# A change to a kernel

A Trainium2 kernel in Tile for eight cores. Each change is traced through the code before it is run; then its result is given, and at the end why.

## The inputs

From the reference program:

~~~python
kernel_name = 'mk_hybrid_d1_jaxref_r4_0f8b5d'
~~~

The reference program's inputs, by name, type and shape, before any split over the cores:

~~~text
L0_attn_a_x: bfloat16 [1, 2048, 512]
L0_attn_a_q_kernel: bfloat16 [512, 512]
L0_attn_a_k_kernel: bfloat16 [512, 128]
L0_attn_a_v_kernel: bfloat16 [512, 128]
L0_attn_a_out_kernel: bfloat16 [512, 512]
L0_attn_b_W_in: bfloat16 [512, 2096]
L0_attn_b_conv_w: bfloat16 [1056, 4]
L0_attn_b_conv_b: bfloat16 [1056]
L0_attn_b_A_log: bfloat16 [16]
L0_attn_b_D_skip: bfloat16 [16]
L0_attn_b_dt_bias: bfloat16 [16]
L0_attn_b_norm_w: bfloat16 [1024]
L0_attn_b_W_out: bfloat16 [1024, 512]
L0_ffn_gate_w: bfloat16 [1408, 512]
L0_ffn_up_w: bfloat16 [1408, 512]
L0_ffn_down_w: bfloat16 [512, 1408]
L0_ffn_gate_s: bfloat16 [1408]
L0_ffn_up_s: bfloat16 [1408]
L0_ffn_down_s: bfloat16 [512]
~~~

## The kernel

This version passes the check below. Parts that the changes do not touch are left out, as marked.

~~~python
import numpy as np
import concourse.bass as bass
from concourse import mybir
BF = mybir.dt.bfloat16
F32 = mybir.dt.float32
I32 = mybir.dt.int32
AF = mybir.ActivationFunctionType
ALU = mybir.AluOpType
AX = mybir.AxisListType
ALLCORES = ("core_a", "core_b", "hbm")
GRP = [list(range(8))]
NI = 11
def input_shard_spec():
    return {"L0_attn_a_x": (None, ALLCORES, None)}
def _tables():
    import ml_dtypes
    p = np.arange(128)
    ident = np.eye(128)
    t1 = (p[:, None] > p[None, :]).astype(np.float32)
    t2 = (p[:, None] <= p[None, :]).astype(np.float32)
    bd = ((p[:, None] // 16) == (np.arange(512)[None, :] // 64)).astype(np.float32)
    ones = np.ones((128, 128))
# ... lines 23 to 29 left out
    rope = np.concatenate([cos, sin], 1).astype(ml_dtypes.bfloat16)
# ... lines 31 to 38 left out
def kernel(tc, ins, outs):
    nc = tc.nc
    V, S, T, G = nc.vector, nc.scalar, nc.tensor, nc.gpsimd
# ... lines 42 to 49 left out
    with ExitStack() as es:
        P = es.enter_context(tc.sbuf_pool(name="pp", bufs=1))
        W = es.enter_context(tc.sbuf_pool(name="ww", bufs=2))
        def pt(shape, dt, name):
            return P.tile(shape, dt, name=name)
        def wt(shape, dt, name, bufs=None):
            return W.tile(shape, dt, name=name, tag=name, **({} if bufs is None else {"bufs": bufs}))
        P0P = tc.sbuf_pool(name="p0s", bufs=1)
        P0 = P0P.__enter__()
        def w0(shape, dt, name):
            return P0.tile(shape, dt, name=name, tag=name, bufs=2)
        def p0t(shape, dt, name):
            return P0.tile(shape, dt, name=name)
        S.preload_act_table_set("natural_log_exp_and_others")
        xt = pt([128, 2, 512], BF, "xt")
        xv = x_d[0].rearrange("(n p) c -> p n c", p=128)
        nc.sync.dma_start(out=xt[:, 0, :], in_=xv[:, 0, :])
        nc.scalar.dma_start(out=xt[:, 1, :], in_=xv[:, 1, :])
        cst = pt([128, 1024], BF, "cst")
        nc.scalar.dma_start(out=cst[:], in_=const_d[:, :])
# ... lines 70 to 73 left out
        bdm = cst[:, 512:1024]
        wqkv = p0t([128, 4, 768], BF, "wqkv")
        nc.sync.dma_start(out=wqkv[:, :, 512:640], in_=ins["L0_attn_a_k_kernel"].rearrange("(k p) n -> p k n", p=128))
        nc.scalar.dma_start(out=wqkv[:, :, 640:768], in_=ins["L0_attn_a_v_kernel"].rearrange("(k p) n -> p k n", p=128))
        rope = pt([128, 2, 64], BF, "rope")
        nc.sync.dma_start(out=rope[:], in_=rope_d[bass.ds(pid * 256, 256), :].rearrange("(n p) c -> p n c", p=128))
        nc.sync.dma_start(out=wqkv[:, :, 0:512], in_=ins["L0_attn_a_q_kernel"].rearrange("(k p) n -> p k n", p=128))
        x1 = pt([128, 2, 512], F32, "x1")
        x2 = pt([128, 2, 512], F32, "x2")
# ... lines 83 to 102 left out
        with nc.allow_non_contiguous_dma(reason="small parameter loads"):
# ... lines 104 to 112 left out
            nc.sync.dma_start(out=cw[:], in_=ins["L0_attn_b_conv_w"][0:1024, :].rearrange("(k p) w -> p k w", p=128))
            nc.sync.dma_start(out=cwB[:], in_=ins["L0_attn_b_conv_w"][1024:1040, :].unsqueeze(0).to_broadcast([8, 16, 4]))
            nc.sync.dma_start(out=cwC[:], in_=ins["L0_attn_b_conv_w"][1040:1056, :].unsqueeze(0).to_broadcast([8, 16, 4]))
            nc.sync.dma_start(out=cbr[:], in_=ins["L0_attn_b_conv_b"].rearrange("(o c) -> o c", o=1))
            nc.sync.dma_start(out=dtb[:], in_=ins["L0_attn_b_dt_bias"].rearrange("(o c) -> o c", o=1))
            nc.sync.dma_start(
                out=alog[:], in_=ins["L0_attn_b_A_log"].rearrange("(o c) -> o c", o=1).to_broadcast([128, 16])
            )
            for e in range(2):
                nc.sync.dma_start(
                    out=dsk[64 * e : 64 * e + 64, :],
                    in_=ins["L0_attn_b_D_skip"].rearrange("(k e) -> e k", e=2)[e : e + 1, :].to_broadcast([64, 8]),
                )
            nc.sync.dma_start(out=nw[:], in_=ins["L0_attn_b_norm_w"].rearrange("(k p) -> p k", p=128))
        eps = pt([128, 2], F32, "eps")
        V.memset(eps[:, 0:1], 1e-5)
        V.memset(eps[:, 1:2], 1e-6)
        def rsq_act(var, n, scale, eps_col, name):
            l = wt([128, n], F32, name + "_l")
            S.activation(l[:], var, AF.Ln, bias=eps[:, eps_col : eps_col + 1], scale=scale)
            r = wt([128, n], F32, name + "_r")
            S.activation(r[:], l[:], AF.Exp, scale=-0.5)
            return r
        def rsq_newton(var, eps_v, name):
            v = wt([128, 1], F32, name + "_v")
            V.tensor_scalar(v[:], var, eps_v, None, op0=ALU.add)
            yi = wt([128, 1], I32, name + "_i")
            V.tensor_scalar(yi[:], v[:].bitcast(I32), 1, None, op0=ALU.logical_shift_right)
            y = wt([128, 1], F32, name + "_y0")
            V.tensor_scalar(y[:].bitcast(I32), yi[:], -1, 1597463007, op0=ALU.mult, op1=ALU.add)
            hv = wt([128, 1], F32, name + "_hv")
            V.tensor_scalar(hv[:], v[:], -0.5, None, op0=ALU.mult)
            for it in range(3):
                a = wt([128, 1], F32, f"{name}_a{it}")
# ... lines 147 to 149 left out
                y = y2
            return y
        def layernorm_gen(src, dst, bank, fast=False, wait=0):
            st = wt([128, 6], F32, "bst")
            V.bn_stats(st[:], src)
            mv = wt([128, 2], F32, "bmv")
            V.bn_aggr(mv[:], st[:])
            if fast:
                r = rsq_act(mv[:, 1:2], 1, 1.0, 0, "lnr")
            else:
                r = rsq_newton(mv[:, 1:2], 1e-5, "lnn")
            xn = wt([128, 512], BF, "xn")
            V.tensor_scalar(xn[:], src, mv[:, 0:1], r[:], op0=ALU.subtract, op1=ALU.mult)
            for _ in range(wait):
                yield
            tp = bank(BF)
            for k in range(4):
                T.transpose(tp[:, 128 * k : 128 * k + 128], xn[:, 128 * k : 128 * k + 128], ident)
            V.tensor_copy(dst, tp[:, 0:512].rearrange("p (k t) -> p k t", k=4))
        def layernorm_T(src, dst, bank, fast=False):
            for _ in layernorm_gen(src, dst, bank, fast):
                pass
        def rsq(var, scale, eps_col, name):
            return rsq_act(var, 1, scale, eps_col, name)
        KVW = 256 + 2 * 136
        send = p0t([128, KVW], BF, "send")
        vsend = send[:, 256:KVW].rearrange("p (c g d) -> p c g d", c=2, g=4)
        V.memset(send[:, 256:KVW], 1.0)
        kv = pt([128, 8, KVW], BF, "kv")
        qT = pt([128, 2, 2, 4, 128], BF, "qT")
        PS = tc.psum_pool(name="p0", bufs=1)
        ps0 = PS.__enter__()
        def p0bank(dt=F32):
            return ps0.tile([128, 512] if dt == F32 else [128, 1024], dt, name="b0" if dt == F32 else "b016", tag="b0", bufs=3)
        with tc.manual_schedule(engines={mybir.EngineType.PE, mybir.EngineType.Activation}):
            xnT1 = p0t([128, 2, 4, 128], BF, "xnT1")
            pk = ps0.tile([128, 2, 256], F32, name="pk")
            pq = [ps0.tile([128, 512], F32, name=f"pq{h}") for h in range(2)]
            for h in range(2):
                layernorm_T(xt[:, h, :], xnT1[:, h], p0bank, fast=True)
                for k in range(4):
                    T.matmul(pk[:, h, :], lhsT=xnT1[:, h, k, :], rhs=wqkv[:, k, 512:768], start=(k == 0), stop=(k == 3))
            ssk = pt([128, 2], F32, "ssk")
            ssq = pt([128, 2], F32, "ssq")
            def rope_apply(src, r, h, nh, nm):
                b = w0([128, nh, 2, 16], BF, "b" + nm)
                S.activation(b[:].rearrange("p a b c -> p (a b c)"), src, AF.Copy)
                rr = w0([128, 64], BF, "rr" + nm)
                V.tensor_scalar(rr[:], rope[:, h, :], r, None, op0=ALU.mult)
                a = w0([128, nh, 32], BF, "a" + nm)
                bb = w0([128, nh, 2, 16], BF, "bb" + nm)
                V.tensor_tensor(a[:], b[:].rearrange("p a b c -> p a (b c)"), rr[:, 0:32].unsqueeze(1).to_broadcast([128, nh, 32]), op=ALU.mult)
                for e in range(2):
                    sb = rr[:, 32 + 16 * e : 48 + 16 * e].unsqueeze(1).to_broadcast([128, nh, 16])
                    V.tensor_tensor(bb[:, :, e, :], b[:, :, 1 - e, :], sb, op=ALU.mult)
                return a, bb
            for h in range(2):
                sq = w0([128, 128], BF, "sqk")
                S.activation(sq[:], pk[:, h, 0:128], AF.Square, accum_out=ssk[:, h : h + 1])
            rk = rsq_act(ssk[:], 2, 1.0 / 128, 1, "rmsk")
            for k in range(4):
                T.matmul(pq[0][:], lhsT=xnT1[:, 0, k, :], rhs=wqkv[:, k, 0:512], start=(k == 0), stop=(k == 3))
            pkt = p0bank()
            kb = P0.tile([128, 2, 4, 2, 16], BF, name="kb")
            V.tensor_copy(kb[:].rearrange("p h g b c -> p h (g b c)"), pk[:, :, 0:128])
            kr = P0.tile([128, 2, 64], BF, name="kr")
            V.tensor_tensor(kr[:], rope[:], rk[:].unsqueeze(2).to_broadcast([128, 2, 64]), op=ALU.mult)
            ka = P0.tile([128, 2, 4, 32], BF, name="ka")
            kbb = P0.tile([128, 2, 4, 2, 16], BF, name="kbb")
            V.tensor_tensor(ka[:], kb[:].rearrange("p h g b c -> p h g (b c)"), kr[:, :, 0:32].unsqueeze(2).to_broadcast([128, 2, 4, 32]), op=ALU.mult)
            for e in range(2):
                V.tensor_tensor(kbb[:, :, :, e, :], kb[:, :, :, 1 - e, :], kr[:, :, 32 + 16 * e : 48 + 16 * e].unsqueeze(2).to_broadcast([128, 2, 4, 16]), op=ALU.mult)
            kf = P0.tile([128, 2, 128], BF, name="kf")
            V.tensor_tensor(kf[:].rearrange("p h c -> p (h c)"), ka[:].rearrange("p h g d -> p (h g d)"), kbb[:].rearrange("p h g b c -> p (h g b c)"), op=ALU.add)
            for h in range(2):
                S.activation(vsend[:, h, :, 0:32], pk[:, h, 128:256].rearrange("p (g d) -> p g d", g=4), AF.Copy)
                for u in range(2):
                    T.matmul(
                        pkt[64 * h : 64 * h + 64, 128 * u : 128 * u + 128],
                        lhsT=kf[:, h, 64 * u : 64 * u + 64],
                        rhs=ident,
                        start=True,
                        stop=True,
                        tile_position=(0, 64 * h),
                        skip_group_check=True,
                    )
            V.tensor_copy(send[:, 0:256], pkt[:, 0:256])
            with tc.collective(replica_groups=GRP, shared_outs=[kv[:]], sems=1) as cc:
                (rs,) = cc.sems
                inc = cc.remote_dma_broadcast_einops(kv[:], send[:], remote_sem=rs, repeat="R p c -> S p R c")
                cc.wait_inc(rs, inc, acquire=[kv[:]])
            with nc.allow_non_contiguous_dma(reason="weight loads"):
                for w_, src in (
                    (wo, ins["L0_attn_a_out_kernel"].rearrange("(k p) n -> p k n", p=128)),
                    (win, ins["L0_attn_b_W_in"].rearrange("(k p) n -> p k n", p=128)),
                    (wout, ins["L0_attn_b_W_out"].rearrange("(k p) n -> p k n", p=128)),
                ):
                    G.tensor_copy(w_[0:1, 0, 0:1], kv[0:1, 0, 0:1])
                    nc.sync.dma_start(out=w_[:], in_=src)
            for k in range(4):
                T.matmul(pq[1][:], lhsT=xnT1[:, 1, k, :], rhs=wqkv[:, k, 0:512], start=(k == 0), stop=(k == 3))
            for h in range(2):
                sq = w0([128, 512], BF, "sqq")
                S.activation(sq[:], pq[h][:], AF.Square, accum_out=ssq[:, h : h + 1])
            rq = rsq_act(ssq[:], 2, 1.0 / 512, 1, "rmsq")
            for h in range(2):
                a, bb = rope_apply(pq[h][:], rq[:, h : h + 1], h, 16, "q")
                f = w0([128, 2, 4, 2, 32], BF, "fq")
                for u in range(2):
                    V.tensor_tensor(
                        f[:, u].rearrange("p j e d -> p e j d"),
                        a[:].rearrange("p (u e j) d -> p u e j d", u=2, e=2)[:, u],
                        bb[:].rearrange("p (u e j) b c -> p u e j (b c)", u=2, e=2)[:, u],
                        op=ALU.add,
                    )
                for u in range(2):
                    pt_ = p0bank()
                    for j in range(4):
                        for c in range(2):
                            T.matmul(
                                pt_[64 * c : 64 * c + 64, 128 * j : 128 * j + 128],
                                lhsT=f[:, u, j].rearrange("p e d -> p (e d)"),
                                rhs=ident,
                                start=True,
                                stop=True,
                                tile_position=(0, 64 * c),
                                skip_group_check=True,
                            )
                    V.tensor_copy(qT[:, h, u].rearrange("p j t -> p (j t)"), pt_[:])
            S.preload_act_table_set("exp_and_others")
        f32s = pt([128, 64], F32, "f32s")
        def f32copy(off, src, n):
            V.tensor_copy(f32s[:, off : off + n], src)
            return f32s[:, off : off + n]
        PS.__exit__(None, None, None)
        P0P.__exit__(None, None, None)
        LATE = es.enter_context(tc.sbuf_pool(name="late", bufs=1, reuse_waits="tile"))
        def lt_(shape, dt, name):
            return LATE.tile(shape, dt, name=name)
        diag = lt_([128, 8, 4, 128], BF, "diag")
        wsend = diag[:].rearrange("p k w t -> p (k w t)")[:, 0:3072].rearrange("p (a n c) -> p a n c", a=2, n=3)
        WA = [pt([128, 8, 3, 512], BF, f"WA{a}") for a in range(2)]
        def weights():
            gsf = f32copy(0, gs[:], 2)
            usf = f32copy(2, us[:], 2)
            dsf = f32copy(4, dsc[:], 4)
            for a in range(2):
                V.tensor_scalar(gw[:, a, :], gw[:, a, :], gsf[:, a : a + 1], None, op0=ALU.mult)
                V.tensor_scalar(uw[:, a, :], uw[:, a, :], usf[:, a : a + 1], None, op0=ALU.mult)
                for k in range(4):
                    V.tensor_scalar(dw[:, a, k, :], dw[:, a, k, :], dsf[:, k : k + 1], None, op0=ALU.mult)
                yield
                tp = mbank(BF)
                for k in range(4):
                    T.transpose(tp[:, 128 * k : 128 * k + 128], gw[:, a, 128 * k : 128 * k + 128], ident)
                    T.transpose(tp[:, 512 + 128 * k : 640 + 128 * k], uw[:, a, 128 * k : 128 * k + 128], ident)
                V.tensor_copy(wsend[:, a, 0:2, :].rearrange("p n c -> p (n c)"), tp[:])
                yield
                tp = mbank(BF)
                for k in range(4):
                    T.transpose(tp[:, 128 * k : 128 * k + 128], dw[:, a, k, :], ident)
                V.tensor_copy(wsend[:, a, 2, :], tp[:, 0:512])
                yield
                with tc.collective(replica_groups=GRP, shared_outs=[WA[a][:]], sems=1) as cc:
                    (rs,) = cc.sems
                    ov = WA[a][:].rearrange("p r n c -> p r (n c)")
                    inc = cc.remote_dma_broadcast_einops(ov, wsend[:, a].rearrange("p n c -> p (n c)"), remote_sem=rs, repeat="R p c -> S p R c")
                    cc.wait_inc(rs, inc, acquire=[WA[a][:]])
        def unit(n):
            return (0, n) if n < 8 else (1, n - 3)
        def gT(k, n):
            a, r = unit(n)
            return WA[a][:, r, 0, 128 * k : 128 * k + 128]
        def uT(k, n):
            a, r = unit(n)
            return WA[a][:, r, 1, 128 * k : 128 * k + 128]
        def dT(n):
            a, r = unit(n)
            return WA[a][:, r, 2, :]
        PSA = tc.psum_pool(name="pa", bufs=1)
        pa = PSA.__enter__()
        def mbank(dt=F32):
            if dt == F32:
                return pa.tile([128, 512], F32, name="mb", tag="mb")
            return pa.tile([128, 1024], BF, name="mb16", tag="mb")
        encT = pt([128, 2, 4, 128], BF, "encT")
        SC = float(1.0 / np.sqrt(np.float32(32.0)))
        pending = []
        def attention():
            def scores(h, u, r):
                sp = [pa.tile([128, 2, 512], F32, name="sp", tag="sp", bufs=3) for _ in range(2)]
                for c in range(2):
                    for e in range(2):
                        o = 64 * c + 32 * e
                        T.matmul(
                            sp[c][:, e, :],
                            lhsT=kv[o : o + 32, r, 128 * u : 128 * u + 128],
                            rhs=qT[o : o + 32, h, u].rearrange("p j t -> p (j t)"),
                            start=True,
                            stop=True,
                            tile_position=(o, 0),
                        )
                return sp
            steps = [(h, u, r) for h in range(2) for u in range(2) for r in range(8)]
            nxt = scores(*steps[0])
            for i, (h, u, r) in enumerate(steps):
                sp = nxt
                if r == 0:
                    acc = pa.tile([128, 8, 34], F32, name="acc", tag="acc")
                prs = []
                for c in range(2):
                    pr = wt([128, 2, 512], BF, "pr", bufs=4)
                    S.activation(pr[:], sp[c][:], AF.Exp, scale=SC)
                    prs.append(pr)
                if i + 1 < len(steps):
                    nxt = scores(*steps[i + 1])
                def pv(c, prs=prs, acc=acc, u=u, r=r):
                    for e in range(2):
                        for j in range(4):
                            o = 256 + 136 * c + 34 * (2 * u + e)
                            T.matmul(
                                acc[:, 4 * e + j, 0:33],
                                lhsT=prs[c][:, e, 128 * j : 128 * j + 128],
                                rhs=kv[:, r, o : o + 33],
                                start=(r == 0 and c == 0 and e == 0 and j == 0),
                                stop=(r == 7 and c == 1 and e == 1 and j == 3),
                                skip_group_check=True,
                            )
                pv(0)
                yield
                pv(1)
                if r == 7:
                    rcp = wt([128, 8], F32, "rcp")
                    V.reciprocal(rcp[:], acc[:, :, 32])
                    enc = wt([128, 8, 32], BF, "enc")
                    V.tensor_tensor(enc[:], acc[:, :, 0:32], rcp[:].unsqueeze(2).to_broadcast([128, 8, 32]), op=ALU.mult)
                    def finish(enc=enc, u=u, h=h):
                        tp = mbank(BF)
                        ev = enc[:].rearrange("p a b -> p (a b)")
                        for e in range(2):
                            T.transpose(tp[:, 128 * e : 128 * e + 128], ev[:, 128 * e : 128 * e + 128], ident)
                        V.tensor_copy(encT[:, h, 2 * u : 2 * u + 2, :], tp[:, 0:256].rearrange("p (e t) -> p e t", e=2))
                    pending.append(finish)
        A = pt([128, 16], F32, "A")
        winBC = pt([128, 4, 2, 8, 16], BF, "winBC")
        cbz = pt([128, 1280], BF, "cbz")
        dtz = pt([128, 16], BF, "dtz")
        diagB = lt_([128, 4, 128], BF, "diagB")
        diagC = lt_([128, 4, 128], BF, "diagC")
        diagD = lt_([128, 8, 128], BF, "diagD")
        zs = lt_([128, 8, 256], BF, "zs")
        xpre = lt_([128, 10, 259], BF, "xpre")
        cwf = pt([128, 40], F32, "cwf")
        bwz = lt_([128, 2, 2, 8, 128], BF, "bwz")
        def weights_b():
            G.memset(cbz[:], 0.0)
            G.memset(dtz[:], 0.0)
            G.tensor_copy(cbz[0:1, 0:1024], cbr[:, 0:1024])
            G.tensor_copy(dtz[0:1, :], dtb[:])
            for m in range(2):
                o = 2048 + 16 * m
                G.tensor_copy(winBC[:, :, m], win[:, :, o : o + 16].unsqueeze(2).to_broadcast([128, 4, 8, 16]))
                o = 1024 + 16 * m
                G.tensor_copy(
                    cbz[0:1, 1024 + 128 * m : 1152 + 128 * m].rearrange("p (a b) -> p a b", a=8),
                    cbr[:, o : o + 16].unsqueeze(1).to_broadcast([1, 8, 16]),
                )
            for c in range(2):
                G.memset(bwz[:, c], 0.0)
            yield
            G.tensor_copy(cwf[:, 0:32], cw[:].rearrange("p k w -> p (k w)"))
            G.tensor_copy(cwf[:, 32:36], cwB[:])
            G.tensor_copy(cwf[:, 36:40], cwC[:])
            for k in range(8):
                for w in range(4):
                    G.tensor_scalar(diag[:, k, w, :], ident, cwf[:, 4 * k + w : 4 * k + w + 1], None, op0=ALU.mult)
                yield
            for w in range(4):
                G.tensor_scalar(diagB[:, w, :], ident, cwf[:, 32 + w : 33 + w], None, op0=ALU.mult)
                G.tensor_scalar(diagC[:, w, :], ident, cwf[:, 36 + w : 37 + w], None, op0=ALU.mult)
            G.tensor_copy(f32s[:, 26:34], dsk[:])
            G.tensor_copy(f32s[:, 34:42], nw[:])
            dskf, nwf = f32s[:, 26:34], f32s[:, 34:42]
            yield
            for k in range(8):
                G.tensor_scalar(diagD[:, k, :], ident, dskf[:, k : k + 1], None, op0=ALU.mult)
                G.tensor_scalar(wout[:, k, :], wout[:, k, :], nwf[:, k : k + 1], None, op0=ALU.mult)
                yield
            al = wt([128, 16], F32, "al")
            G.tensor_scalar(al[:], alog[:], 87.0, None, op0=ALU.min)
            ae = wt([128, 16], F32, "ae")
            S.activation(ae[:], al[:], AF.Exp)
            G.tensor_scalar(A[:], ae[:], -1.0, None, op0=ALU.mult)
            yield
        x3 = x1
        xn3T = pt([128, 4, 259], BF, "xn3T")
        def ffn(xin, h, xout, bank, tanh=False, fast=False, split=False):
            xT = wt([128, 4, 128], BF, "fxT")
            yield from layernorm_gen(xin, xT[:], bank, fast=fast, wait=3 if tanh else 0)
            yield
            if not tanh and not split:
                S.preload_act_table_set("silu_and_others")
            hid = wt([128, NI, 128], BF, "hid")
            sg = wt([128, NI, 128], BF, "sg", bufs=1)
            step = 3 if tanh else 4
            for n0 in range(0, NI, step):
                n1 = min(NI, n0 + step)
# ... lines 457 to 462 left out
                sgv = sg[:, n0:n1, :].rearrange("p n t -> p (n t)")
                if tanh:
                    gb = wt([128, 384], BF, "gb")
                    V.tensor_copy(gb[:, 0:w], pg[:, 0:w])
                    yield
                    th = wt([128, 384], BF, "th")
                    S.activation(th[:, 0:w], gb[:, 0:w], AF.Tanh, scale=0.5)
                    hg_ = wt([128, 384], BF, "hgt")
                    V.tensor_scalar(hg_[:, 0:w], th[:, 0:w], 0.5, 0.5, op0=ALU.mult, op1=ALU.add)
                    V.tensor_tensor(sgv, hg_[:, 0:w], gb[:, 0:w], op=ALU.mult)
                else:
                    S.activation(sgv, pg[:, 0:w], AF.Silu)
                pu = bank()
                for n in range(n0, n1):
                    o = 128 * (n - n0)
                    for k in range(4):
                        T.matmul(pu[:, o : o + 128], lhsT=uT(k, n), rhs=xT[:, k, :], start=(k == 0), stop=(k == 3))
                V.tensor_tensor(hid[:, n0:n1, :].rearrange("p n t -> p (n t)"), sgv, pu[:, 0:w], op=ALU.mult)
                yield
            if not tanh and not split:
                S.preload_act_table_set("natural_log_exp_and_others")
            po = bank()
            for n in range(NI):
                T.matmul(po[:], lhsT=hid[:, n, :], rhs=dT(n), start=(n == 0), stop=(n == NI - 1))
                if tanh and n % 3 == 2:
                    yield True
            V.tensor_tensor(xout, xin, po[:], op=ALU.add)
            yield
        def chain1(h, bank, tanh=False):
            po = bank()
            for j in range(4):
                T.matmul(po[:], lhsT=encT[:, h, j, :], rhs=wo[:, j, :], start=(j == 0), stop=(j == 3))
                if tanh and j == 1:
                    yield True
            V.tensor_tensor(x1[:, h, :], xt[:, h, :], po[:], op=ALU.add)
            yield
            yield from ffn(x1[:, h, :], h, x2[:, h, :], bank, tanh=tanh, fast=not tanh)
            yield from layernorm_gen(x2[:, h, :], xn3T[:, :, 3 + 128 * h : 131 + 128 * h], bank, fast=not tanh, wait=3 if tanh else 0)
            yield
        def run(gen):
            for _ in gen:
                pass
        actorder = es.enter_context(tc.manual_schedule(engines={mybir.EngineType.Activation}))
        cur = [mbank]
        def anybank(dt=F32):
            return cur[0](dt)
        with tc.manual_schedule(engines={mybir.EngineType.PE}):
            holding = False
            side = weights()
            for i, _ in enumerate(attention()):
                if not holding:
                    while pending:
                        pending.pop(0)()
                if i == 8:
                    run(side)
                    run(weights_b())
                if i == 17:
                    side = chain1(0, anybank, tanh=True)
                if i != 16:
                    holding = bool(next(side, False))
            while holding:
                holding = bool(next(side, False))
            while pending:
                pending.pop(0)()
        PSA.__exit__(None, None, None)
        PSB = tc.psum_pool(name="pb", bufs=8)
        pb = PSB.__enter__()
        def bank(dt=F32):
            if dt == F32:
                return pb.tile([128, 512], F32, name="xb", tag="xb")
            return pb.tile([128, 1024], BF, name="xb16", tag="xb")
        cur[0] = bank
        if True:
            S.preload_act_table_set("natural_log_exp_and_others")
            hs = pt([128, 4, 3], BF, "hs")
            hg = pt([128, 9, 12], BF, "hg")
            V.memset(hg[:, 0, :], 0.0)
            xs = lt_([128, 10, 256], BF, "xs")
            xdt = lt_([128, 2, 1024], BF, "xdt")
            xT_ = lt_([128, 2, 1024], BF, "xT_")
            dtA = pt([128, 2, 16], BF, "dtA")
            dtR = pt([128, 2, 16, 16], BF, "dtR")
            ecum = pt([128, 2, 2, 128], BF, "ecum")
            cp = pt([128, 2, 2, 128], BF, "cp")
            tot = pt([128, 2, 2], F32, "tot")
            etot = pt([128, 2, 2], F32, "etot")
            S0 = pt([128, 2, 2, 64], F32, "S0")
            Mt = kv[:].rearrange("p r c -> p (r c)")[:, 0:4096].rearrange("p (c h t) -> p c h t", c=2, h=16)
            gath = win[:].rearrange("p k n -> p (k n)")[:, 0:8192].rearrange("p (r n c) -> p r n c", r=8, n=2)
            osend = encT[:].rearrange("p h k t -> p h (k t)")
            def inx(h, q):
                c0 = 3 + 128 * h
                px = bank()
                nm = 4 if q < 2 else 2
                for m in range(nm):
                    for k in range(4):
                        if q < 2:
                            o = 1024 + 128 * (4 * q + m)
                            lt = win[:, k, o : o + 128]
                        else:
                            lt = winBC[:, k, m].rearrange("p a b -> p (a b)")
                        T.matmul(px[:, 128 * m : 128 * m + 128], lhsT=lt, rhs=xn3T[:, k, c0 : c0 + 128], start=(k == 0), stop=(k == 3))
                V.tensor_copy(xpre[:, 4 * q : 4 * q + nm, c0 : c0 + 128], px[:, 0 : 128 * nm].rearrange("p (m t) -> p m t", m=nm))
            def inz(h, q):
                c0 = 3 + 128 * h
                pz = bank()
                for m in range(4):
                    n = 4 * q + m
                    for k in range(4):
                        T.matmul(pz[:, 128 * m : 128 * m + 128], lhsT=win[:, k, 128 * n : 128 * n + 128], rhs=xn3T[:, k, c0 : c0 + 128], start=(k == 0), stop=(k == 3))
                S.activation(zs[:, 4 * q : 4 * q + 4, 128 * h : 128 * h + 128], pz[:].rearrange("p (m t) -> p m t", m=4), AF.Silu)
            def conv(h, q):
                t0 = 128 * h
                pc = bank()
                nm = 4 if q < 2 else 2
                for i in range(nm):
                    m = 4 * q + i
                    o = 128 * i
                    for w in range(4):
                        dg = diag[:, m, w, :] if m < 8 else (diagB if m == 8 else diagC)[:, w, :]
                        T.matmul(pc[:, o : o + 128], lhsT=dg, rhs=xpre[:, m, t0 + w : t0 + w + 128], start=(w == 0), stop=False)
                    T.matmul(pc[:, o : o + 128], lhsT=cbz[:, 128 * m : 128 * m + 128], rhs=ones, start=False, stop=True)
                S.activation(xs[:, 4 * q : 4 * q + nm, t0 : t0 + 128], pc[:, 0 : 128 * nm].rearrange("p (m t) -> p m t", m=nm), AF.Silu)
            run(chain1(1, bank))
            run(side)
            V.tensor_copy(hs[:], xn3T[:, :, 256:259])
            with tc.collective(replica_groups=GRP, shared_outs=[hg[:, 1:9, :]], sems=1) as cc:
# ... lines 590 to 593 left out
            for c in range(2):
                for k in range(4):
                    T.matmul(pd[:, 16 * c : 16 * c + 16], lhsT=xn3T[:, k, 3 + 128 * c : 131 + 128 * c], rhs=win[:, k, 2080:2096], start=(k == 0), stop=False)
                T.matmul(pd[:, 16 * c : 16 * c + 16], lhsT=ones, rhs=dtz[:], start=False, stop=True)
            ab = wt([128, 32], F32, "ab")
            mx = wt([128, 32], F32, "mx")
            V.tensor_scalar(mx[:], pd[:, 0:32], 0.0, None, op0=ALU.max)
            V.scalar_tensor_tensor(ab[:], pd[:, 0:32], 0.0, mx[:], op0=ALU.min, op1=ALU.subtract)
            e1 = wt([128, 32], F32, "e1")
            S.activation(e1[:], ab[:], AF.Exp)
            l1 = wt([128, 32], F32, "l1")
            S.activation(l1[:], e1[:], AF.Ln, bias=1.0)
            dt = pt([128, 2, 16], F32, "dt")
            V.tensor_tensor(dt[:].rearrange("p c h -> p (c h)"), mx[:], l1[:], op=ALU.add)
            da = wt([128, 2, 16], F32, "da")
            V.tensor_tensor(da[:], dt[:], A[:].unsqueeze(1).to_broadcast([128, 2, 16]), op=ALU.mult)
            V.tensor_scalar(dtA[:], da[:], -104.0, None, op0=ALU.max)
            V.tensor_copy(dtR[:], dtA[:].unsqueeze(3).to_broadcast([128, 2, 16, 16]))
            for q in range(3):
                inx(1, q)
            pf = bank()
            T.matmul(pf[:, 0:32], lhsT=T1, rhs=dtA[:].rearrange("p c h -> p (c h)"), start=True, stop=True)
            ef = wt([128, 32], F32, "ef")
            S.activation(ef[:], pf[:, 0:32], AF.Exp)
            wv = pt([128, 2, 16], F32, "wv")
            V.tensor_tensor(wv[:].rearrange("p c h -> p (c h)"), ef[:], dt[:].rearrange("p c h -> p (c h)"), op=ALU.mult)
            pcu = bank()
            for c in range(2):
                for g in range(2):
                    o = 256 * c + 128 * g
                    T.matmul(pcu[:, o : o + 128], lhsT=dtR[:, c, 8 * g : 8 * g + 8, :].rearrange("p a b -> p (a b)"), rhs=T2, start=True, stop=True)
            S.activation(ecum[:].rearrange("p c g t -> p (c g t)"), pcu[:], AF.Exp)
            V.tensor_copy(tot[:], pcu[:].rearrange("p (c g t) -> p c g t", c=2, g=2)[:, :, :, 127])
            S.activation(etot[:], tot[:], AF.Exp)
            def decay(c, q):
                t1s = wt([128, 4, 128], BF, "t1s")
                V.tensor_tensor(t1s[:], T1.unsqueeze(1).to_broadcast([128, 4, 128]), dtA[:, c, 4 * q : 4 * q + 4].unsqueeze(2).to_broadcast([128, 4, 128]), op=ALU.mult)
                pl = bank()
                for m in range(4):
                    T.matmul(pl[:, 128 * m : 128 * m + 128], lhsT=t1s[:, m, :], rhs=T2, start=True, stop=True)
                S.activation(Mt[:, c, 4 * q : 4 * q + 4, :].rearrange("p m t -> p (m t)"), pl[:], AF.Exp)
            for q in range(3):
# ... lines 636 to 642 left out
            for m in range(10):
                for k in range(4):
                    if m < 8:
                        o = 1024 + 128 * m
                        lt = win[:, k, o : o + 128]
                    else:
                        lt = winBC[:, k, m - 8].rearrange("p a b -> p (a b)")
                    T.matmul(ph[:, 4 * m : 4 * m + 3], lhsT=lt, rhs=halo[:, 3 * k : 3 * k + 3], start=(k == 0), stop=(k == 3))
            V.tensor_copy(xpre[:, :, 0:3], ph[:, 0:40].rearrange("p (m f) -> p m f", m=10)[:, :, 0:3])
            S.preload_act_table_set("silu_and_others")
            def chunk_state(c):
# ... lines 654 to 658 left out
                for g in range(2):
                    dst = bwz[:, c, g].rearrange("p h m -> p (h m)")
                    dst = bass.AP(dst.tensor, dst.offset, [list(dst.ap[0]), [144, 8], [1, 16]])
                    V.tensor_tensor(dst, bt[:].unsqueeze(1).to_broadcast([128, 8, 16]), wv[:, c, 8 * g : 8 * g + 8].unsqueeze(2).to_broadcast([128, 8, 16]), op=ALU.mult)
                tp = bank(BF)
                for k in range(8):
# ... lines 665 to 671 left out
            def chunk_mask(c):
                tsl = slice(128 * c, 128 * c + 128)
                hq = "p (h q) -> p h q"
                V.tensor_tensor(xdt[:, c, :].rearrange(hq, h=16), xT_[:, c, :].rearrange(hq, h=16), dt[:, c].unsqueeze(2).to_broadcast([128, 16, 64]), op=ALU.mult)
                pg = bank()
                T.matmul(pg[:, 0:128], lhsT=xs[0:16, 8, tsl], rhs=xs[0:16, 9, tsl], start=True, stop=True)
                gm = wt([128, 128], BF, "gm")
                V.tensor_tensor(gm[:], pg[:, 0:128], T2, op=ALU.mult)
                V.tensor_tensor(cp[:, c], ecum[:, c], xs[:, 9, tsl].unsqueeze(1).to_broadcast([128, 2, 128]), op=ALU.mult)
                for q in range(4):
                    V.tensor_tensor(Mt[:, c, 4 * q : 4 * q + 4, :], Mt[:, c, 4 * q : 4 * q + 4, :], gm[:].unsqueeze(1).to_broadcast([128, 4, 128]), op=ALU.mult)
# ... lines 683 to 734 left out
            H = pt([128, 2, 2, 64], BF, "H")
# ... lines 736 to 784 left out
~~~

## The check

Each version is built for the chip and then run in the instruction-level simulator with its race detector on. The run must end, and the outputs must be finite and agree with the reference within bounds. A version can fail by a data race, a semaphore race, a deadlock, NaN or inf, wrong values, a read of memory that it has not written, or a refusal by the build. The simulator fills memory that was never written with NaN and refuses most reads of bytes that still belong to an earlier tile. Tile gives a tile its slot at its first write; tiles of one tag take their slots in the order in which the code first writes them, while other ready work may be reordered; a deadlock over slots is found when the kernel is built. The race detector takes semaphore waits and drains, with what follows from them, as order. Queue order serves between TensorE's matmuls and transposes, except in the row-tile case below; on another engine it does not order a compute instruction's write after an earlier compute instruction's read, whatever the distance. It also counts as data races, when nothing orders them, two engines on one PSUM bank and 32-partition quadrant, reads included; two matmuls from different row tiles of one tiling mode into one bank and quadrant; and two Pool instructions in which different Q7 cores both read or both write the same 16 partitions, the cores being counted from each operand's start partition. A wait on an engine's compute instruction covers its earlier compute instructions. Most reads of SBUF or PSUM bytes last written under another tensor's name are refused, padding included.

## Change 1, to the kernel above

~~~diff
--- before.py
+++ after.py
@@ -177,39 +177,38 @@
         V.memset(send[:, 256:KVW], 1.0)
         kv = pt([128, 8, KVW], BF, "kv")
         qT = pt([128, 2, 2, 4, 128], BF, "qT")
-        PS = tc.psum_pool(name="p0", bufs=1)
-        ps0 = PS.__enter__()
-        def p0bank(dt=F32):
-            return ps0.tile([128, 512] if dt == F32 else [128, 1024], dt, name="b0" if dt == F32 else "b016", tag="b0", bufs=3)
+        PSA = tc.psum_pool(name="pa", bufs=1)
+        pa = PSA.__enter__()
+        def sptile():
+            return pa.tile([128, 2, 512], F32, name="sp", tag="sp", bufs=3)
+        def mbank(dt=F32):
+            if dt == F32:
+                return pa.tile([128, 512], F32, name="mb", tag="mb")
+            return pa.tile([128, 1024], BF, name="mb16", tag="mb")
         with tc.manual_schedule(engines={mybir.EngineType.PE, mybir.EngineType.Activation}):
             xnT1 = p0t([128, 2, 4, 128], BF, "xnT1")
-            pk = ps0.tile([128, 2, 256], F32, name="pk")
-            pq = [ps0.tile([128, 512], F32, name=f"pq{h}") for h in range(2)]
+            spa, spb, spc = sptile(), sptile(), sptile()
+            pk = spa[:, 0, :].rearrange("p (h c) -> p h c", h=2)
+            pkt = spa[:, 1, :]
+            pq = [spc[:, h, :] for h in range(2)]
+            tps = [spb[:, h, :].bitcast(BF) for h in range(2)]
+            lns = [layernorm_gen(xt[:, h, :], xnT1[:, h], lambda dt, h=h: tps[h], fast=True, wait=1) for h in range(2)]
             for h in range(2):
-                layernorm_T(xt[:, h, :], xnT1[:, h], p0bank, fast=True)
+                next(lns[h])
+            for h in range(2):
+                for _ in lns[h]:
+                    pass
+            for h in range(2):
                 for k in range(4):
                     T.matmul(pk[:, h, :], lhsT=xnT1[:, h, k, :], rhs=wqkv[:, k, 512:768], start=(k == 0), stop=(k == 3))
             ssk = pt([128, 2], F32, "ssk")
             ssq = pt([128, 2], F32, "ssq")
-            def rope_apply(src, r, h, nh, nm):
-                b = w0([128, nh, 2, 16], BF, "b" + nm)
-                S.activation(b[:].rearrange("p a b c -> p (a b c)"), src, AF.Copy)
-                rr = w0([128, 64], BF, "rr" + nm)
-                V.tensor_scalar(rr[:], rope[:, h, :], r, None, op0=ALU.mult)
-                a = w0([128, nh, 32], BF, "a" + nm)
-                bb = w0([128, nh, 2, 16], BF, "bb" + nm)
-                V.tensor_tensor(a[:], b[:].rearrange("p a b c -> p a (b c)"), rr[:, 0:32].unsqueeze(1).to_broadcast([128, nh, 32]), op=ALU.mult)
-                for e in range(2):
-                    sb = rr[:, 32 + 16 * e : 48 + 16 * e].unsqueeze(1).to_broadcast([128, nh, 16])
-                    V.tensor_tensor(bb[:, :, e, :], b[:, :, 1 - e, :], sb, op=ALU.mult)
-                return a, bb
             for h in range(2):
                 sq = w0([128, 128], BF, "sqk")
                 S.activation(sq[:], pk[:, h, 0:128], AF.Square, accum_out=ssk[:, h : h + 1])
             rk = rsq_act(ssk[:], 2, 1.0 / 128, 1, "rmsk")
             for k in range(4):
-                T.matmul(pq[0][:], lhsT=xnT1[:, 0, k, :], rhs=wqkv[:, k, 0:512], start=(k == 0), stop=(k == 3))
-            pkt = p0bank()
+                T.matmul(pq[0], lhsT=xnT1[:, 0, k, :], rhs=wqkv[:, k, 0:512], start=(k == 0), stop=(k == 3))
             kb = P0.tile([128, 2, 4, 2, 16], BF, name="kb")
             V.tensor_copy(kb[:].rearrange("p h g b c -> p h (g b c)"), pk[:, :, 0:128])
             kr = P0.tile([128, 2, 64], BF, name="kr")
@@ -247,14 +246,23 @@
                     G.tensor_copy(w_[0:1, 0, 0:1], kv[0:1, 0, 0:1])
                     nc.sync.dma_start(out=w_[:], in_=src)
             for k in range(4):
-                T.matmul(pq[1][:], lhsT=xnT1[:, 1, k, :], rhs=wqkv[:, k, 0:512], start=(k == 0), stop=(k == 3))
-            for h in range(2):
+                T.matmul(pq[1], lhsT=xnT1[:, 1, k, :], rhs=wqkv[:, k, 0:512], start=(k == 0), stop=(k == 3))
+            def q_start(h):
                 sq = w0([128, 512], BF, "sqq")
-                S.activation(sq[:], pq[h][:], AF.Square, accum_out=ssq[:, h : h + 1])
-            rq = rsq_act(ssq[:], 2, 1.0 / 512, 1, "rmsq")
-            for h in range(2):
-                a, bb = rope_apply(pq[h][:], rq[:, h : h + 1], h, 16, "q")
-                f = w0([128, 2, 4, 2, 32], BF, "fq")
+                S.activation(sq[:], pq[h], AF.Square, accum_out=ssq[:, h : h + 1])
+                rq = rsq_act(ssq[:, h : h + 1], 1, 1.0 / 512, 1, "rmsq")
+                b = w0([128, 16, 2, 16], BF, "bq")
+                S.activation(b[:].rearrange("p a b c -> p (a b c)"), pq[h], AF.Copy)
+                return b, rq
+            def q_finish(h, b, rq):
+                rr = w0([128, 64], BF, "rrq")
+                V.tensor_scalar(rr[:], rope[:, h, :], rq[:], None, op0=ALU.mult)
+                a = w0([128, 16, 32], BF, "aq")
+                bb = w0([128, 16, 2, 16], BF, "bbq")
+                V.tensor_tensor(a[:], b[:].rearrange("p a b c -> p a (b c)"), rr[:, 0:32].unsqueeze(1).to_broadcast([128, 16, 32]), op=ALU.mult)
+                for e in range(2):
+                    V.tensor_tensor(bb[:, :, e, :], b[:, :, 1 - e, :], rr[:, 32 + 16 * e : 48 + 16 * e].unsqueeze(1).to_broadcast([128, 16, 16]), op=ALU.mult)
+                f = pt([128, 2, 4, 2, 32], BF, f"fq{h}")
                 for u in range(2):
                     V.tensor_tensor(
                         f[:, u].rearrange("p j e d -> p e j d"),
@@ -262,8 +270,9 @@
                         bb[:].rearrange("p (u e j) b c -> p u e j (b c)", u=2, e=2)[:, u],
                         op=ALU.add,
                     )
+                yield
                 for u in range(2):
-                    pt_ = p0bank()
+                    pt_ = mbank()
                     for j in range(4):
                         for c in range(2):
                             T.matmul(
@@ -276,12 +285,17 @@
                                 skip_group_check=True,
                             )
                     V.tensor_copy(qT[:, h, u].rearrange("p j t -> p (j t)"), pt_[:])
+                    yield
+            q0 = q_start(0)
+            for _ in q_finish(0, *q0):
+                pass
+            q1 = q_finish(1, *q_start(1))
+            next(q1)
             S.preload_act_table_set("exp_and_others")
         f32s = pt([128, 64], F32, "f32s")
         def f32copy(off, src, n):
             V.tensor_copy(f32s[:, off : off + n], src)
             return f32s[:, off : off + n]
-        PS.__exit__(None, None, None)
         P0P.__exit__(None, None, None)
         LATE = es.enter_context(tc.sbuf_pool(name="late", bufs=1, reuse_waits="tile"))
         def lt_(shape, dt, name):
@@ -326,18 +340,15 @@
         def dT(n):
             a, r = unit(n)
             return WA[a][:, r, 2, :]
-        PSA = tc.psum_pool(name="pa", bufs=1)
-        pa = PSA.__enter__()
-        def mbank(dt=F32):
-            if dt == F32:
-                return pa.tile([128, 512], F32, name="mb", tag="mb")
-            return pa.tile([128, 1024], BF, name="mb16", tag="mb")
         encT = pt([128, 2, 4, 128], BF, "encT")
         SC = float(1.0 / np.sqrt(np.float32(32.0)))
         pending = []
+        cur = [mbank]
+        def anybank(dt=F32):
+            return cur[0](dt)
         def attention():
             def scores(h, u, r):
-                sp = [pa.tile([128, 2, 512], F32, name="sp", tag="sp", bufs=3) for _ in range(2)]
+                sp = [sptile() for _ in range(2)]
                 for c in range(2):
                     for e in range(2):
                         o = 64 * c + 32 * e
@@ -384,7 +395,7 @@
                     enc = wt([128, 8, 32], BF, "enc")
                     V.tensor_tensor(enc[:], acc[:, :, 0:32], rcp[:].unsqueeze(2).to_broadcast([128, 8, 32]), op=ALU.mult)
                     def finish(enc=enc, u=u, h=h):
-                        tp = mbank(BF)
+                        tp = anybank(BF)
                         ev = enc[:].rearrange("p a b -> p (a b)")
                         for e in range(2):
                             T.transpose(tp[:, 128 * e : 128 * e + 128], ev[:, 128 * e : 128 * e + 128], ident)
@@ -481,6 +492,8 @@
                 yield
             if not tanh and not split:
                 S.preload_act_table_set("natural_log_exp_and_others")
+            if tanh:
+                yield "down"
             po = bank()
             for n in range(NI):
                 T.matmul(po[:], lhsT=hid[:, n, :], rhs=dT(n), start=(n == 0), stop=(n == NI - 1))
@@ -503,27 +516,26 @@
             for _ in gen:
                 pass
         actorder = es.enter_context(tc.manual_schedule(engines={mybir.EngineType.Activation}))
-        cur = [mbank]
-        def anybank(dt=F32):
-            return cur[0](dt)
         with tc.manual_schedule(engines={mybir.EngineType.PE}):
-            holding = False
-            side = weights()
+            holding = state = False
+            def first_side():
+                yield from q1
+                yield from weights()
+            side = first_side()
             for i, _ in enumerate(attention()):
                 if not holding:
                     while pending:
                         pending.pop(0)()
-                if i == 8:
+                if i == 13:
                     run(side)
                     run(weights_b())
                 if i == 17:
                     side = chain1(0, anybank, tanh=True)
-                if i != 16:
-                    holding = bool(next(side, False))
-            while holding:
-                holding = bool(next(side, False))
-            while pending:
-                pending.pop(0)()
+                if i != 16 and not (state == "down" and i > 27):
+                    state = next(side, False)
+                    if state == "down" and i <= 27:
+                        state = next(side, False)
+                    holding = state is True
         PSA.__exit__(None, None, None)
         PSB = tc.psum_pool(name="pb", bufs=8)
         pb = PSB.__enter__()
@@ -532,6 +544,8 @@
                 return pb.tile([128, 512], F32, name="xb", tag="xb")
             return pb.tile([128, 1024], BF, name="xb16", tag="xb")
         cur[0] = bank
+        while pending:
+            pending.pop(0)()
         if True:
             S.preload_act_table_set("natural_log_exp_and_others")
             hs = pt([128, 4, 3], BF, "hs")
~~~

### Trace

1. Hunks in order.
 - Hunk 1: pool `p0` and `p0bank` go. Pool `pa` opens early with `sptile` and `mbank`. `pk`, `pkt`, `pq` and `tps` become views of three `sp` tiles. Both layernorms run head, head, tail, tail. `rope_apply` goes.
 - Hunk 2: `q_start` and `q_finish` replace the joint q loop, with `rq` taken per half.
 - Hunk 3: `f` moves from `w0` to `pt`, the q transposes use tag `mb`, `q1` is left suspended, and the `PS` exit goes.
 - Hunk 4: the old `PSA` block goes; `cur` and `anybank` move up; `finish` uses `anybank`.
 - Hunk 5: `ffn` yields "down" before its last `po` when `tanh` is set.
 - Hunk 6: the driver loop has a new side stream, `weights_b` runs at i == 13, the draining loops go, and the last `finish` runs after pool `pb` opens.

2. PSUM size. `sp` is [128,2,512] F32, 4096 bytes, 2 banks, with 3 bufs: 6 banks. `mb` is 1 bank. `acc` is 8*34*4 = 1088 bytes, padded to 1 bank. The total is 8 of 8 banks, and `p0` no longer exists beside it.

3. Does each view stay in one bank? `spa[:, 0, :]` is 512 F32, one bank, split 2 by 256 for `pk`; `pkt` is the second bank of `spa`. `pq[0]` and `pq[1]` are the two banks of `spc`. `tps[h]` is bank h of `spb` seen as 1024 bf16, and only 0:512 is written and read. Each transpose writes 128 contiguous bf16 elements, so every pair is an aligned word. The copy reads the same bytes under the same tile. Whether a size-changing `bitcast` is accepted is not shown; the printed `v[:].bitcast(I32)` keeps the size.

4. Accumulation in `pk`. The matmuls run h=0, k=0..3, then h=1, k=0..3. The `start` of h=1 clears bits over the whole bank, as the Trainium skill's PSUM page says, but h=0 has already had its last add, and data is not cleared. `pkt` lies in another bank, and each of its matmuls is a complete group with `start=True, stop=True`. The tile positions (0,0) and (0,64) are column tiles of one row tile, writing disjoint partitions.

5. Who shares a bank? ACT reads `pk` in `Square` and in the `vsend` copy, and V reads it into `kb`. All are accesses to one bank of one tile, which Tile serializes between engines. PE writes `pq[1]` while ACT may read `pq[0]`: different banks. V reads `tps[0]` while PE writes `tps[1]`: different banks again.

6. Two layernorms in flight. `wait=1` suspends each generator after `xn`. Tags `bst`, `bmv`, `lnr_l`, `lnr_r`, `xn` have 2 bufs from pool `ww`, so both halves hold one each. The lambda binds `h=h`, so each tail gets its own bank. The tails run to exhaustion before the `pk` matmuls read `xnT1`.

7. Slots of `sp` and a possible cycle. First writes run `spb`, `spa`, `spc`: three slots, no wait. `scores(0)` needs two. `spb` is free after the layernorm copies; `spa` after the `vsend` and `send` copies, none of which needs later PE work. `scores(1)` needs `spc` and a step-0 tile. `spc` is last read by the `Copy` in `q_start(1)`, which is traced before the first attention `Exp` and needs no later PE work. The step-0 tile is freed by that `Exp`. No wait points backwards in the PE order.

8. q halves. `q_start(0)` squares `pq[0]` into `ssq[:, 0:1]`; `rsq_act` reads only that column, already written. `rq` is [128,1] and serves as the scalar operand of `rr`. For half 1 the column is `ssq[:, 1:2]`, and `pq[1]` is complete before `q_start(1)` reads it. The `w0` tags hold two bufs and are used twice.

9. Does the suspended `q1` read a closed pool? `next(q1)` runs through the adds into `f` and stops at the first `yield`. What remains reads `f`, `ident`, `mbank` and writes `qT`. `a`, `bb`, `b` belong to `P0` but have had their last use; `f` is now `pt(..., f"fq{h}")`, outside `P0`. That closes it. The two names cost 1024 bytes each, 2 KiB more; the printed allocations do not allow a total.

10. Pool order. `P0P` now exits while `PSA` is open, although it was entered earlier. They are an SBUF and a PSUM pool; no printed line shows whether nesting must hold across spaces. Left as a residual risk.

11. First trips of the loop. At i=0 `q1` does u=0, at i=1 u=1; `weights` then yields six times, i=2..7, and ends at i=8. `scores` for step 16, the first with h=1, is traced as the loop goes from i=15, so `qT[:, 1]` is written by then. The `run(side)` at i=13 finds an exhausted generator. `weights_b` then writes `diag`, whose bytes `wsend` used; the collectives reading them were traced earlier under the same tile, so Tile orders the overwrite.

12. Trips 17 to 31, `mb` having one slot. `chain1` yields True at i=17, so `holding` is set. i=18 continues the same `po` and yields None. Was any `finish` blocked at i=18? The one for step 15 ran at i=16, where `holding` is False, and `chain1` reads `encT[:, 0]` from i=17. Layernorm waits take i=19,20,21; the plain yield i=22. The four groups n0=0,3,6,9 yield twice each, i=23..30, as far as the printed lines go (457 to 462 are left out). "down" arrives at i=31.

13. Can `po` be half accumulated when `PSA` exits? At i=31 the value is "down", i is above 27, so the inner `next` is skipped; `po = bank()` lies after that yield. `holding` is False and no `mb` tile is open. The later `run(side)` calls `anybank` with `cur[0] = bank`, so `po` comes from `pb`.

14. `finish` for step 23 runs at i=24, between `gb`'s copy out of `pg` and `pu = bank()`. With tanh, `pg` has no printed reader after that copy, so the `mb` slot can be freed. `finish` for step 31 is popped after `cur[0] = bank` and before `chain1(1, bank)` reads `encT[:, 1]`.

15. The side stream now suspends with `hid` live while `chain1(1)` makes its own. `hid` takes the default 2 bufs, one each. `sg` has 1 buf, but the side's last read of it, into `hid`, precedes "down", so no cycle arises. `run(side)` then writes `x2[:, 0]` and the first half of `xn3T`, before the printed later `inx` calls.

16. Weighing. No race, missing write or slot cycle was found. The riskiest new access is `q1` resuming after `P0P` exits, closed by `f = pt(...)`; next is `po` across `PSA`'s exit, closed by `yield "down"` landing at i=31. What remains uncertain is the builder's view of pool nesting, the bitcast and 2 KiB of space. The forecast is that the version should pass.

Verdict before the run: it passes the check (chance of passing: 83 in 100).

### Result

The version passed the check.

## Why change 1 passed

A near version read memory that it had not written, or went out of bounds:

~~~text
concourse.bass_interp.WorkerFailure: Worker process crashed during simulation: 1 (exit code 1), 2 (exit code 1), 3 (exit code 1), 4 (exit code 1), 5 (exit code 1), 6 (exit code 1), 7 (exit code 1), 8 (exit code 1)
Worker 1 raised RuntimeError: Attempt to read data for sbuf tensor encT_327 (id: 73) accessed memory that's uninitialized
(The other workers' errors are in this exception's `raised`, and on stderr.)
~~~

From that version to this one:

~~~diff
--- before.py
+++ after.py
@@ -344,4 +344,7 @@
         SC = float(1.0 / np.sqrt(np.float32(32.0)))
         pending = []
+        cur = [mbank]
+        def anybank(dt=F32):
+            return cur[0](dt)
         def attention():
             def scores(h, u, r):
@@ -393,5 +396,5 @@
                     V.tensor_tensor(enc[:], acc[:, :, 0:32], rcp[:].unsqueeze(2).to_broadcast([128, 8, 32]), op=ALU.mult)
                     def finish(enc=enc, u=u, h=h):
-                        tp = mbank(BF)
+                        tp = anybank(BF)
                         ev = enc[:].rearrange("p a b -> p (a b)")
                         for e in range(2):
@@ -490,4 +493,6 @@
             if not tanh and not split:
                 S.preload_act_table_set("natural_log_exp_and_others")
+            if tanh:
+                yield "down"
             po = bank()
             for n in range(NI):
@@ -512,9 +517,6 @@
                 pass
         actorder = es.enter_context(tc.manual_schedule(engines={mybir.EngineType.Activation}))
-        cur = [mbank]
-        def anybank(dt=F32):
-            return cur[0](dt)
         with tc.manual_schedule(engines={mybir.EngineType.PE}):
-            holding = False
+            holding = state = False
             def first_side():
                 yield from q1
@@ -530,6 +532,9 @@
                 if i == 17:
                     side = chain1(0, anybank, tanh=True)
-                if i != 16:
-                    holding = bool(next(side, False))
+                if i != 16 and not (state == "down" and i > 27):
+                    state = next(side, False)
+                    if state == "down" and i <= 27:
+                        state = next(side, False)
+                    holding = state is True
         PSA.__exit__(None, None, None)
         PSB = tc.psum_pool(name="pb", bufs=8)
@@ -540,4 +545,6 @@
             return pb.tile([128, 1024], BF, name="xb16", tag="xb")
         cur[0] = bank
+        while pending:
+            pending.pop(0)()
         if True:
             S.preload_act_table_set("natural_log_exp_and_others")
~~~

The place that broke is the last `finish`. Step 31, with h=1, u=1, r=7, yields after `pv(0)`; only when the generator is resumed does `pv(1)` run and `pending.append(finish)` execute. The loop then ends, so no trip pops that entry. It alone writes `encT[:, 1, 2:4, :]` before `chain1(1, bank)` reads it through `lhsT=encT[:, h, j, :]` for j=2 and 3.

The near version goes from the loop straight to `PSA.__exit__` and then to `pb`, with no `while pending`. Its message, a read of uninitialized `encT`, fits this; the message names the tensor, not the reader, so the matmul in `chain1` is the likely reader.

In this version `pending.pop(0)()` runs after `cur[0] = bank` and before `run(chain1(1, bank))`. `tp = anybank(BF)` therefore takes its bank from the open pool `pb`, not from the closed `pa`. The deciding rule, that bytes must be written before they are read, comes from the check and the message.

The `yield "down"` keeps `po` from being open across the pool exit: by the printed yields it falls at i=31, and `po = bank()` comes after it. That part has no message of its own; no run of the drain alone, without it, is shown.

On a chip. No chip run of this version is shown, and a pass in the simulator leaves that open.

The trace in hindsight. Step 14 decided it, with step 13 beside it: the step 31 `finish` is popped in `pb` before `chain1(1, bank)`. Step 16 ranked `q1` first and `po` second and left the last `finish` out, whereas the near run failed on `encT`.

Step 1 is false in its numbering from "Hunk 3" on: the driver loop of its "Hunk 6" is in hunk 8 of nine, and the move of `f` under "Hunk 3" is in hunk 2. Step 11 is false in "as the loop goes from i=15": `scores` for step 16 is traced before the yield of i=15, after body 14; `q1` still ends its `qT` writes at i=1.

The pass settles, for the builder, the pool exit order of step 10, the `bitcast` of step 3 and the 2 KiB of step 9. Step 12 rested on left-out lines in `ffn`.

To carry over. When the drain after a generator-driven loop is moved or removed, find the work queued on the generator's final resume, and check that it still runs, in an open pool, before the first read of what it writes.
